# A change to a kernel

A Trainium2 kernel in raw Bass. Each change is traced through the code before it is run; then its result is given, and at the end why.

## The inputs

From the reference program:

~~~python
kernel_name = 'mk_perceiver_d4_seqx_r4_5fe394'
~~~

The reference program's inputs, by name, type and shape:

~~~text
x: float32 [64, 32, 256]
ctx_1024: float32 [64, 257, 256]
fside_BxSxS2_0: float32 [64, 32, 257]
mask_Bx1xS2x1_bk0: bool [64, 1, 257, 1]
L0_xattn_q1W: float32 [256, 256]
L0_xattn_w1W: float32 [256, 256]
L0_xattn_o1W: float32 [256, 256]
L0_xattn_q2W: float32 [256, 256]
L0_xattn_w2W: float32 [256, 256]
L0_xattn_o2W: float32 [256, 256]
L0_xattn_ffW1: float32 [256, 1024]
L0_xattn_ffb1: float32 [1024]
L0_xattn_ffW2: float32 [1024, 256]
L0_xattn_ffb2: float32 [256]
L0_xattn_g1: float32 [256]
L0_xattn_b1: float32 [256]
L0_xattn_g2: float32 [256]
L0_xattn_b2: float32 [256]
L0_xattn_g3: float32 [256]
L0_xattn_b3: float32 [256]
L0_attn_W_qkv: float32 [256, 768]
L0_attn_b_qkv: float32 [768]
L0_attn_W_out: float32 [256, 256]
L0_attn_b_out: float32 [256]
L0_ffn_gate_w: float32 [256, 8]
L0_ffn_gate_b: float32 [8]
L0_ffn_w1: float32 [8, 256, 512]
L0_ffn_b1: float32 [8, 512]
L0_ffn_w2: float32 [8, 512, 256]
L0_ffn_b2: float32 [8, 256]
L1_xattn_w_q: float32 [256, 256]
L1_xattn_w_kv: float32 [256, 512]
L1_xattn_w_proj: float32 [256, 256]
L1_xattn_w_rel: float32 [1, 16]
L1_attn_Wq: float32 [256, 256]
L1_attn_Wv: float32 [256, 256]
L1_attn_q_norm_w: float32 [16, 16]
L1_attn_v_norm_w: float32 [16, 16]
L1_ffn_Wq: float32 [256, 256]
L1_ffn_bq: float32 [256]
L1_ffn_Wk: float32 [256, 256]
L1_ffn_bk: float32 [256]
L1_ffn_Wv: float32 [256, 256]
L1_ffn_bv: float32 [256]
L1_ffn_Wo: float32 [256, 256]
L1_ffn_bo: float32 [256]
L1_ffn_g1: float32 [256]
L1_ffn_be1: float32 [256]
L1_ffn_g2: float32 [256]
L1_ffn_be2: float32 [256]
L1_ffn_Wg: float32 [256, 8]
L1_ffn_bg: float32 [8]
L1_ffn_We: float32 [8, 256, 256]
L1_ffn_bexp: float32 [8, 256]
L2_xattn_w_sim: float32 [768]
L2_xattn_b_sim: float32 [1]
L2_xattn_W_qv: float32 [1024, 256]
L2_xattn_b_qv: float32 [256]
L2_attn_W_Q: float32 [256, 256]
L2_attn_W_K: float32 [256, 256]
L2_attn_W_V: float32 [256, 256]
L2_ffn_W_exp: float32 [256, 1024]
L2_ffn_b_exp: float32 [1024]
L2_ffn_up_weights: float32 [10, 512, 2, 2]
L2_ffn_up_bias: float32 [1024]
L2_ffn_down_weights: float32 [10, 512, 2, 2]
L2_ffn_W_con: float32 [1024, 256]
L2_ffn_b_con: float32 [256]
L2_ffn_down_bias: float32 [256]
L3_xattn_Wq: float32 [256, 256]
L3_xattn_bq: float32 [256]
L3_xattn_Wk: float32 [256, 256]
L3_xattn_bk: float32 [256]
L3_xattn_Wv: float32 [256, 256]
L3_xattn_bv: float32 [256]
L3_xattn_beta_risk: float32 []
L3_xattn_beta_prio: float32 []
L3_xattn_beta_impl: float32 []
L3_attn_q_w: float32 [16, 64, 256]
L3_attn_q_b: float32 [16, 1, 64]
L3_attn_k_w: float32 [16, 64, 256]
L3_attn_k_b: float32 [16, 1, 64]
L3_attn_v_w: float32 [16, 64, 256]
L3_attn_v_b: float32 [16, 1, 64]
L3_attn_l_w: float32 [256, 1024]
L3_attn_l_b: float32 [1, 256]
L3_ffn_Wr: float32 [256, 16]
L3_ffn_Wg: float32 [16, 256, 128]
L3_ffn_Wu: float32 [16, 256, 128]
L3_ffn_Wd: float32 [16, 128, 256]
L3_ffn_Sg: float32 [256, 256]
L3_ffn_Su: float32 [256, 256]
L3_ffn_Sd: float32 [256, 256]
~~~

## The kernel

This version passes the check below. Parts that the changes do not touch are left out, as marked.

~~~python
import concourse.bass as bass
from concourse import mybir
from contextlib import ExitStack, contextmanager
P = 128
D = 256
KC = D // P
B = 64
S = 32
N = B * S
M = 257
BLK = 512
NB = N // BLK
GT = 128
NG = N // GT
KCH = [(0, 128), (128, 128), (256, 1)]
HALF = BLK // 2
START = 1
# ... lines 18 to 23 left out
AX = mybir.AxisListType.X
# ... lines 25 to 27 left out
class Core:
# ... lines 29 to 33 left out
        self.turn = 0
# ... lines 35 to 38 left out
            def _(pool):
                for s in self.banks[0]:
                    pool.sem_inc(s, START)
        self.banks8 = ctx.enter_context(nc.psum_tensor("banks8", [P, 8, BLK], F32))
        self.psum = [self.banks8[:, i, :] for i in range(8)]
        self.x = self.keep("x_T", [P, KC, N])
        self.consts = {name: self.keep(name, list(dram[name].shape)) for name in CONSTS}
        self.ident = self.consts["ident"]
        self.mean_w = self.keep("mean_w", [P, P])
        self.eps = self.keep("eps", [P, 2])
    def keep(self, name, shape, dt=F32):
        return self.ctx.enter_context(self.nc.sbuf_tensor(f"sb_{name}", shape, dt))
@contextmanager
def phase(core, *names):
# ... lines 53 to 59 left out
        def _(pool):
            for s in stale:
                if core.turn:
                    pool.sem_clear(s)
                pool.sem_inc(s, START)
        yield (block, *bank[:len(names)])
    core.turn += 1
def bcast(ap, n, at=1):
    a = ap.unsqueeze(at)
    shape = list(a.shape)
    shape[at] = n
    return a.broadcast_to(shape)
# ... lines 72 to 83 left out
def layer_norm(core, src, dst, scale_shift=None, add=None, jobs=(), mc=KC):
# ... lines 85 to 89 left out
    with ExitStack() as mem:
        def sb(name, shape):
            return mem.enter_context(nc.sbuf_tensor(f"{name}_{core.turn}", shape, F32))
# ... lines 93 to 193 left out
        def _(pool):
            for t in range(NB):
                pool.wait_ge(rstd_ready, START + t + 1)
                if t >= 2:
                    pool.wait_ge(spread, START + t - 1)
                nc.gpsimd.tensor_tensor(diag[:, t % 2, :, :], bcast(core.ident[:, :], 4),
                                        bcast(rstd[:, 4 * t:4 * t + 4], P, 2), ALU.mult).then_inc(diag_ready, 1)
        @block.vector
        def _(dve):
            def centre(t):
                dve.wait_ge(mean_ready, START + t + 1)
                nc.vector.tensor_tensor(cen[:, :, blk(t)], src[:, :, blk(t)], bcast(core.psum[t % 2], KC),
                                        ALU.subtract).then_inc(centred, 1)
            def scale(t):
# ... lines 208 to 238 left out
def linear(core, w, src, dst, bias=None, kind="copy", kc=KC, mc=KC):
    linears(core, (w, src, dst, bias), kind=kind, kc=kc, mc=mc)
def linears(core, *jobs, kind="copy", kc=KC, mc=KC):
# ... lines 242 to 246 left out
    with phase(core, "product_ready", "free_act", "free_dve", "loaded") as (block, ready, free_act, free_dve, loaded):
# ... lines 248 to 262 left out
        def take(eng, which, free):
            eng.sem_inc(free, per)
            for i, (w, src, dst, bias) in enumerate(jobs):
                with eng.Fori(0, NB // unroll) as r:
                    for n in range(unroll * mc):
# ... lines 268 to 271 left out
                        out, got = dst[:, m, blk(r * unroll + u)], core.psum[n][:, :]
# ... lines 273 to 283 left out
            def _(act):
                take(act, 0, free_act)
        @block.vector
        def _(dve):
            take(dve, 1, free_dve)
# ... lines 289 to 292 left out
        def _(sp):
            sp.dma_start(core.x[:, :, :], core.dram["x"].rearrange("(k p) n -> p k n", p=P)).then_inc(loaded, 16)
            for i, (name, tile) in enumerate(core.consts.items()):
                sp.dma_start(tile[:, :], core.dram[name]).then_inc(loaded, 16)
            sp.wait_ge(loaded, START + 16 * (1 + len(core.consts)))
        @block.gpsimd
        def _(pool):
            nc.gpsimd.memset(core.mean_w[:, :], 1.0 / D).then_inc(done, 1)
            nc.gpsimd.memset(core.eps[:, 0:1], 1e-5).then_inc(done, 1)
            nc.gpsimd.memset(core.eps[:, 1:2], 1e-8).then_inc(done, 1)
            pool.wait_ge(done, START + 3)
# ... lines 304 to 306 left out
        def _(sp):
            for tile, source in pairs:
                sp.dma_start(tile, source).then_inc(loaded, 16)
            sp.wait_ge(loaded, START + 16 * len(pairs))
def load_pending(core, block, loaded):
    pairs, core.pending = core.pending, []
    @block.sync
    def _(sp):
        for tile, source in pairs:
            sp.dma_start(tile, source).then_inc(loaded, 16)
        if pairs:
            sp.wait_ge(loaded, START + 16 * len(pairs))
# ... lines 319 to 323 left out
        def _(sp):
            sp.dma_start(chunks(out), src[:, :, :]).then_inc(stored, 16)
            sp.wait_ge(stored, START + 16)
def self_attention(core, kind, still, moving, v, out, chunk_n, scale=1.0, mask=None, residual=False):
# ... lines 328 to 336 left out
    with ExitStack() as mem:
        def sb(name, shape):
            return mem.enter_context(nc.sbuf_tensor(f"{name}_{core.turn}", shape, F32))
# ... lines 340 to 351 left out
        top, neg, total, inv = (sb(n, [P, 4, 4]) for n in ("top", "neg", "total", "inv"))
# ... lines 353 to 362 left out
        v_bank = core.psum[7]
# ... lines 364 to 380 left out
        if seg:
            @block.sync
            def _(sp):
# ... lines 384 to 396 left out
                with sp.Fori(0, NG // 2 - 1) as r:
                    for j in range(2):
# ... lines 399 to 403 left out
                        sp.wait_ge(scores_ready, START + (g + 1) * Q)
# ... lines 405 to 409 left out
                for j in range(2):
                    sp.wait_ge(stored[j], START + 16 * (NG // 2))
            @block.gpsimd
            def _(pool):
# ... lines 414 to 420 left out
                with pool.Fori(0, NG // 2 - 1) as r:
                    for j in range(2):
                        pool.wait_ge(scores_ready, START + (2 * r + j + 1) * Q)
                        stage(2 * r + j + 2, j)
        else:
            @block.gpsimd
            def _(pool):
                def stage(g, j):
                    nc.gpsimd.tensor_copy(v_st[j][:, :, :], v[:, :, blk(g, GT)]).then_inc(v_staged, 1)
                    for c in range(chunk_n):
                        nc.gpsimd.tensor_tensor(
                            a_st[j][:, c * hp:(c + 1) * hp, :], bcast(still[:, c, blk(g, GT)], hp),
                            bcast(heads_of[:, 0:hp], GT, 2), ALU.mult).then_inc(staged, 1)
                stage(0, 0)
                for j in range(2):
                    nc.gpsimd.memset(v_use[j][:, :, :, :], 0.0).then_inc(zeroed, 1)
                stage(1, 1)
                with pool.Fori(0, NG // 2 - 1) as r:
                    for j in range(2):
                        pool.wait_ge(scores_ready, START + (2 * r + j + 1) * Q)
# ... lines 441 to 444 left out
        def _(pe):
            def values(g, j):
                pe.wait_ge(v_staged, START + g + 1)
                pe.wait_ge(v_ready, START + g)
# ... lines 449 to 457 left out
            def scores(g, j, n):
# ... lines 459 to 467 left out
                ins.then_inc(scores_ready, 1)
            def result(g, j, n, last):
# ... lines 470 to 473 left out
                if n == 0:
                    pe.wait_ge(v_ready, START + g + 1)
                for u in range(4 * n, 4 * n + 4):
# ... lines 477 to 479 left out
                    if first:
                        pe.wait_ge(out_taken, START + g * outs + max(0, o - 1))
                        if o == 1 and not (last and g == NG - 1):
                            pe.wait_ge(v_ready, START + g + 2)
# ... lines 484 to 487 left out
                    else:
                        h = u % hp
                        at = o * hp * (P + dh) + h * P
# ... lines 491 to 494 left out
                    if done:
                        ins.then_inc(out_ready, 1)
# ... lines 497 to 516 left out
        def _(act):
            def values(g, j):
# ... lines 519 to 525 left out
                ins.then_inc(v_ready, 1)
# ... lines 527 to 530 left out
            def exps(g, j, n):
                act.wait_ge(negated, START + g * Q + n + 1)
                sl = slot(j, n)
                for u in range(4):
                    ins = nc.scalar.activation(p[:, sl, u, :], s[:, sl, u, :], ACT.Exp, bias=neg[:, sl, u:u + 1],
                                               scale=scale, accum_out=total[:, sl, u:u + 1])
                ins.then_inc(exped, 1)
# ... lines 538 to 552 left out
            else:
                act.wait_ge(zeroed, START + 2)
# ... lines 555 to 562 left out
        def _(dve):
            def mask_quad(g, j, n):
                dve.wait_ge(scores_ready, START + g * Q + n + 1)
                sl = slot(j, n)
                sc = core.psum[sl].rearrange("p (u w) -> p u w", u=4)
# ... lines 568 to 571 left out
                nc.vector.tensor_tensor(s[:, sl, :, :], sc, bcast(mask[:, :], 4), ALU.add).then_inc(masked, 1)
                dve.wait_ge(masked, START + g * Q + n + 1)
                nc.vector.tensor_reduce(top[:, sl, :], s[:, sl, :, :], AX, ALU.max).then_inc(topped, 1)
                dve.wait_ge(topped, START + g * Q + n + 1)
                nc.vector.tensor_scalar(neg[:, sl, :], top[:, sl, :], -scale, None, ALU.mult)\
                  .then_inc(negated, 1)
            def norm(g, j, n):
                sl = slot(j, n)
                dve.wait_ge(exped, START + g * Q + n + 1)
                nc.vector.reciprocal(inv[:, sl, :], total[:, sl, :]).then_inc(inverted, 1)
                dve.wait_ge(inverted, START + g * Q + n + 1)
                nc.vector.tensor_tensor(p[:, sl, :, :], p[:, sl, :, :], bcast(inv[:, sl, :], P, 2), ALU.mult)\
                  .then_inc(normed, 1)
            def take(g, j, o):
                dve.wait_ge(out_ready, START + g * outs + o + 1)
                bank = core.psum[6 + o % 2]
                if seg:
                    if o == 0:
                        dve.wait_ge(stored[j], START + (g - j) * 8)
                    nc.vector.tensor_copy(
                        o_e[j][:, :, 32 * o:32 * o + 32].rearrange("e s (u t) -> e u s t", u=4),
                        bank[0:16, :].rearrange("e (u s t) -> e u s t", u=4, t=8)).then_inc(out_taken, 1)
                elif residual:
                    nc.vector.tensor_tensor(out[:, o, blk(g, GT)], out[:, o, blk(g, GT)], bank[:, 0:GT], ALU.add)\
                      .then_inc(out_taken, 1)
                else:
                    nc.vector.tensor_copy(out[:, o, blk(g, GT)], bank[:, 0:GT]).then_inc(out_taken, 1)
            def step(i, j, n, last):
                later = ahead(i, j, n, 2, last)
                if later:
                    mask_quad(*later)
                later = ahead(i, j, n, 1, last)
                if softmax and later:
                    norm(*later)
                for o in finished(n):
                    take(i, j, o)
            for m in range(2):
                mask_quad(m // Q, m // Q % 2, m % Q)
# ... lines 610 to 615 stand in the diff
        def sb(name, *shape):
            return [mem.enter_context(nc.sbuf_tensor(f"{name}{j}_{core.turn}", list(shape), F32)) for j in range(2)]
        v_tok, s, p, pt = sb("v_tok", P, 4, D), sb("s", P, 4, P), sb("p", P, 4, P), sb("pt", P, 4, P)
        top, neg, total, inv = (sb(n, P, 4) for n in ("top", "neg", "total", "inv"))
        (block, v_made, v_ready, scores_ready, masked, topped, negated, exped, inverted, normed, p_turned,
         pt_ready, out_ready, out_taken, loaded) = mem.enter_context(
            phase(core, "v_made", "v_ready", "scores_ready", "masked", "topped", "negated", "exped", "inverted",
                  "normed", "p_turned", "pt_ready", "out_ready", "out_taken", "loaded"))
        load_pending(core, block, loaded)
        def tokens(t, u):
            return slice(t * BLK + u * P, t * BLK + (u + 1) * P)
        @block.tensor
        def _(pe):
            def scores(t):
                if t >= 2:
                    pe.wait_ge(masked, START + t - 1)
                for u in range(4):
                    for c in range(KC):
                        ins = pe.matmul(core.psum[t % 2][:, u * P:(u + 1) * P], q[:, c, tokens(t, u)],
                                        k[:, c, tokens(t, u)], start=(c == 0), stop=(c == KC - 1))
                ins.then_inc(scores_ready, 1)
            def values(t):
                if t >= 1:
                    pe.wait_ge(v_ready, START + t)
                for u in range(4):
                    for c in range(KC):
                        ins = pe.matmul(core.psum[4 + u // 2][:, u % 2 * D:(u % 2 + 1) * D], x[:, c, tokens(t, u)],
                                        wv[:, c, :], start=(c == 0), stop=(c == KC - 1))
                ins.then_inc(v_made, 1)
            def result(t):
                pe.wait_ge(normed, START + t + 1)
# ... lines 647 to 655 left out
                pe.wait_ge(v_ready, START + t + 1)
# ... lines 657 to 662 left out
                ins.then_inc(out_ready, 1)
# ... lines 664 to 669 left out
        def _(act):
            def exps(t):
# ... lines 672 to 678 left out
                ins.then_inc(exped, 1)
            def values(t):
                act.wait_ge(v_made, START + t + 1)
                if t >= 2:
                    act.wait_ge(out_ready, START + t - 1)
                nc.scalar.copy(v_tok[t % 2][:, :, :], core.banks8[:, 4:6, :].rearrange("p b (u f) -> p (b u) f", u=2))\
                  .then_inc(v_ready, 1)
# ... lines 686 to 697 left out
        def _(dve):
            def softmax(t):
                dve.wait_ge(scores_ready, START + t + 1)
                if t >= 2:
                    dve.wait_ge(exped, START + t - 1)
                j = t % 2
                nc.vector.tensor_tensor(s[j][:, :, :], core.psum[j].rearrange("p (u w) -> p u w", u=4),
                                        bcast(mask[:, :], 4), ALU.add).then_inc(masked, 1)
                dve.wait_ge(masked, START + t + 1)
                nc.vector.tensor_reduce(top[j][:, :], s[j][:, :, :], AX, ALU.max).then_inc(topped, 1)
                dve.wait_ge(topped, START + t + 1)
                nc.vector.tensor_scalar(neg[j][:, :], top[j][:, :], -scale, None, ALU.mult).then_inc(negated, 1)
            def norm(t):
                dve.wait_ge(exped, START + t + 1)
                j = t % 2
                nc.vector.reciprocal(inv[j][:, :], total[j][:, :]).then_inc(inverted, 1)
                dve.wait_ge(inverted, START + t + 1)
                nc.vector.tensor_tensor(p[j][:, :, :], p[j][:, :, :], bcast(inv[j][:, :], P, 2), ALU.mult)\
                  .then_inc(normed, 1)
# ... lines 717 to 719 left out
            for t in range(NB):
# ... lines 721 to 724 left out
                dve.wait_ge(out_ready, START + t + 1)
                nc.vector.tensor_tensor(out[:, :, blk(t)], out[:, :, blk(t)], core.banks8[:, 6:8, :], ALU.add)\
                  .then_inc(out_taken, 1)
def tail_values(core, wv, tails):
    nc = core.nc
    with ExitStack() as mem:
        last = mem.enter_context(nc.sbuf_tensor(f"last_{core.turn}", [P, KC, B], F32))
        v = mem.enter_context(nc.sbuf_tensor(f"v_last_{core.turn}", [B, D], F32))
        block, loaded, made, taken, kept = mem.enter_context(phase(core, "loaded", "made", "taken", "kept"))
        @block.sync
        def _(sp):
            sp.dma_start(last[:, :, :], chunks(core.dram["ctx_last_t"])).then_inc(loaded, 16)
            sp.wait_ge(taken, START + 1)
            sp.dma_start(tails, v[:, :]).then_inc(kept, 16)
            sp.wait_ge(kept, START + 16)
        @block.tensor
        def _(pe):
            pe.wait_ge(loaded, START + 16)
            for k in range(KC):
                ins = pe.matmul(core.psum[0][0:B, 0:D], last[:, k, :], wv[:, k, :], start=(k == 0),
                                stop=(k == KC - 1))
            ins.then_inc(made, 1)
        @block.vector
        def _(dve):
            dve.wait_ge(made, START + 1)
            nc.vector.tensor_copy(v[:, :], core.psum[0][0:B, 0:D]).then_inc(taken, 1)
def cross_attention(core, q, wk, wv, out, ctx_t, tails, mask=None, rel=None):
    nc = core.nc
    SC = 0.25
    masked = mask is not None
    with ExitStack() as mem:
        def sb(name, shape, dt=F32):
            return mem.enter_context(nc.sbuf_tensor(f"{name}_{core.turn}", shape, dt))
# ... lines 758 to 773 left out
        top, neg, total, inv = (sb(n, [P, 4]) for n in ("top", "neg", "total", "inv"))
# ... lines 775 to 794 left out
        def _(sp):
# ... lines 796 to 800 left out
            def fetch_tail(b, j):
                sp.dma_start(v_last[j][:, :], tails[bass.ds(b, 1), :].broadcast_to([P, D])).then_inc(tail_in[j], 16)
# ... lines 803 to 805 left out
            with sp.Fori(0, B // 2 - 1) as r:
                for j in range(2):
# ... lines 808 to 811 left out
                    else:
                        sp.wait_ge(v_made, START + 2 * r + j + 1)
# ... lines 814 to 819 left out
        def _(pool):
            def pad(b, j):
                for c in range(KC):
                    nc.gpsimd.tensor_tensor(q_pad[j][:, c * 8:c * 8 + 8, :], bcast(q[:, c, blk(b, S)], 8),
                                            bcast(core.consts["head_of_8"][:, :], S, 2), ALU.mult)\
                      .then_inc(padded, 1)
# ... lines 826 to 837 left out
            def prepare(b, j):
                pool.wait_ge(inverted, START + 2 * b + 2)
                pool.wait_ge(tail_in[j], of_parity(b, j, 16))
                pool.wait_ge(owned, START + b)
                nc.gpsimd.tensor_tensor(last_part[:, :, :], v_last[j][:, :].rearrange("p (n f) -> p n f", n=4),
                                        bcast(p_last[:, :], 64, 2), ALU.mult).then_inc(prepared, 1)
                nc.gpsimd.tensor_tensor(own_inv[:, :, :], bcast(core.consts["own_head"][:, :], 4),
                                        bcast(inv[:, :], 64, 2), ALU.mult).then_inc(prepared, 1)
# ... lines 846 to 858 left out
        def _(pe):
# ... lines 860 to 866 left out
            def values(b, j):
# ... lines 868 to 880 left out
            def scores(b, j):
# ... lines 882 to 892 left out
            def turn(b, ahead):
                pe.wait_ge(exped, START + b + 1)
                pe.wait_ge(k_ready, START + b + 1 + min(ahead, 1))
                for c in range(2):
                    for n in range(4):
                        ins = pe.transpose(banks[:, 4 + c, n * P:(n + 1) * P], p[:, n, c * P:(c + 1) * P],
                                           core.ident[:, :])
                ins.then_inc(p_turned, 1)
# ... lines 901 to 939 left out
        def _(act):
# ... lines 941 to 943 left out
            def exps(b):
                act.wait_ge(p_turned, START + b)
                act.wait_ge(inverted, START + 2 * b)
                for h, (n0, n1) in enumerate(halves):
                    act.wait_ge(negated, START + 2 * b + h + 1)
                    for n in range(n0, n1):
                        ins = nc.scalar.activation(p[:, n, :], s[:, n, :], ACT.Exp, bias=neg[:, n:n + 1],
                                                   scale=SC if rel is None else 1.0, accum_out=total[:, n:n + 1])
# ... lines 952 to 964 left out
            def values(b, j):
                act.wait_ge(v_made, START + b + 1)
                nc.scalar.copy(v_tok[j][:, :, :], banks[:, 6, :].rearrange("p (c f) -> p c f", c=2))\
                  .then_inc(v_ready, 1)
# ... lines 969 to 1018 left out
def cross_single(core, q, out, ctx_t, ctx_rows, row_w, row_src, row_bias, phi=None, phi_w=None, tops=None):
    nc = core.nc
    CONST = BLK - 1
    with ExitStack() as mem:
        def sb(name, *shape):
            return [mem.enter_context(nc.sbuf_tensor(f"{name}{j}_{core.turn}", list(shape), F32)) for j in range(2)]
# ... lines 1025 to 1029 left out
        top, neg, total, inv, const = (sb(n, P, 1) for n in ("top", "neg", "total", "inv", "const"))
# ... lines 1031 to 1093 left out
        def _(pe):
            def scores(g, j):
# ... lines 1096 to 1107 left out
            def turn(g, j):
                pe.wait_ge(normed, START + g + 1)
                if not isinstance(g, int) or g >= 2:
                    pe.wait_ge(pt_ready, START + g - 1)
                for c in range(2):
                    pe.transpose(banks[:, 2 + j, c * P:(c + 1) * P], p[j][:, c * P:(c + 1) * P], core.ident[:, :])
                pe.transpose(banks[0:4, 2 + j, 2 * P:3 * P], p_last[j][:, :], core.ident[:, :])\
                  .then_inc(p_turned, 1)
            def result(g, j):
# ... lines 1117 to 1144 left out
        def _(act):
            def exps(g, j):
                act.wait_ge(negated, START + g + 1)
                if not isinstance(g, int) or g >= 2:
                    act.wait_ge(p_turned, START + g - 1)
                nc.scalar.activation(p[j][:, :], s[j][:, :], ACT.Exp, bias=neg[j][:, 0:1],
                                     accum_out=total[j][:, 0:1]).then_inc(exped, 1)
            def turned(g, j):
# ... lines 1153 to 1214 left out
def gates(core, x, parts, w, bias, gate_rows, experts, shared=0, aside=()):
    nc = core.nc
    E = experts
    with ExitStack() as mem:
        def sb(name, shape, dt=F32):
            return mem.enter_context(nc.sbuf_tensor(f"{name}_{core.turn}", shape, dt))
        z, e = sb("z", [P, NG, E]), sb("e", [P, NG, E])
        top, total, inv = (sb(n, [P, NG]) for n in ("top", "total", "inv"))
        best, which = sb("best", [P, NG, 8]), sb("which", [P, NG, 8], U32)
        at = sb("at", [P, NG, 8])
# ... lines 1225 to 1228 left out
        (block, logits_ready, step, exped, found, turned, taken, kept, filled, aside_done, highs) = mem.enter_context(
            phase(core, "logits_ready", "step", "exped", "found", "turned", "taken", "kept", "filled",
                  "aside_done", "highs"))
# ... lines 1232 to 1244 left out
        def _(act):
            for t in range(NB):
                nc.scalar.copy(parts[0][:, :, blk(t)], x[:, :, blk(t)]).then_inc(highs, 1)
            act.wait_ge(step, START + 3)
            nc.scalar.activation(e[:, :, :], z[:, :, :], ACT.Exp).then_inc(exped, 1)
        @block.gpsimd
        def _(pool):
            nc.gpsimd.memset(ones[:, :], 1.0).then_inc(filled, 1)
            for n, f in enumerate(aside):
                f().then_inc(aside_done, 1)
            if aside:
                pool.wait_ge(aside_done, START + len(aside))
        @block.sync
        def _(sp):
            sp.wait_ge(filled, START + 1)
            sp.wait_ge(taken, START + 1)
            sp.dma_start(gate_rows[0:E, :], gate_t[:, :]).then_inc(kept, 16)
            for j in range(shared):
                sp.dma_start(gate_rows[E + j:E + j + 1, :], ones[:, :]).then_inc(kept, 16)
            sp.wait_ge(kept, START + 16 * (1 + shared))
# ... lines 1265 to 1301 left out
def experts_sum(core, kind, x, acc, gate_rows, experts, w1, w2, b1=None, b2=None, hidden=None,
# ... lines 1303 to 1306 left out
    with ExitStack() as mem:
        def sb(name, shape, dt=F32):
            return mem.enter_context(nc.sbuf_tensor(f"{name}_{core.turn}", shape, dt))
# ... lines 1310 to 1503 left out
def rms_norm(core, t, w):
    nc = core.nc
    with ExitStack() as mem:
        def sb(name, shape):
            return mem.enter_context(nc.sbuf_tensor(f"{name}_{core.turn}", shape, F32))
        sq, std, inv = sb("sq", [P, 2, KC, BLK]), sb("std", [P, 2, KC, BLK]), sb("inv", [P, 2, KC, BLK])
        block, squared, mean_ready, std_ready, inverted, done = mem.enter_context(
            phase(core, "squared", "mean_ready", "std_ready", "inverted", "done"))
        @block.gpsimd
        def _(pool):
            for n in range(NB):
                if n >= 2:
                    pool.wait_ge(mean_ready, START + n - 1)
                nc.gpsimd.tensor_tensor(sq[:, n % 2, :, :], t[:, :, blk(n)], t[:, :, blk(n)], ALU.mult)\
                  .then_inc(squared, 1)
        @block.tensor
        def _(pe):
            for n in range(NB):
                pe.wait_ge(squared, START + n + 1)
                if n >= 2:
                    pe.wait_ge(std_ready, START + n - 1)
                for k in range(KC):
                    ins = pe.matmul(core.psum[2 * (n % 2) + k], core.consts["same_head"][:, :],
                                    sq[:, n % 2, k, :], start=True, stop=True)
                ins.then_inc(mean_ready, 1)
        @block.scalar
        def _(act):
            for n in range(NB):
                act.wait_ge(mean_ready, START + n + 1)
                if n >= 2:
                    act.wait_ge(inverted, START + n - 1)
                nc.scalar.activation(std[:, n % 2, :, :], core.banks8[:, 2 * (n % 2):2 * (n % 2) + 2, :], ACT.Sqrt,
                                     bias=core.eps[:, 1:2]).then_inc(std_ready, 1)
        @block.vector
        def _(dve):
            for n in range(NB):
                dve.wait_ge(std_ready, START + n + 1)
                nc.vector.reciprocal(inv[:, n % 2, :, :], std[:, n % 2, :, :]).then_inc(inverted, 1)
                dve.wait_ge(inverted, START + n + 1)
                dve.wait_ge(squared, START + n + 1)
                for k in range(KC):
                    nc.vector.scalar_tensor_tensor(out=t[:, k, blk(n)], in0=inv[:, n % 2, k, :],
                                                   scalar=w[:, k:k + 1], in1=t[:, k, blk(n)], op0=ALU.mult,
                                                   op1=ALU.mult).then_inc(done, 1)
# ... lines 1548 to 1550 left out
        def _(dve):
            for n, f in enumerate(steps):
                f().then_inc(step, 1)
                dve.wait_ge(step, START + n + 1)
class Butterfly:
    HIDDEN, STAGES = 4 * D, 10
    def __init__(self, core, mem, name, stage_w, backwards, source, result, row_source=None, row_result=None):
        self.core, self.stage_w, self.backwards = core, stage_w, backwards
        self.source, self.result, self.row_source, self.row_result = source, result, row_source, row_result
        def sb(n, *shape):
            return mem.enter_context(core.nc.sbuf_tensor(f"{name}_{n}", list(shape), F32))
# ... lines 1562 to 1567 left out
        self.stage_in0, self.stage_in1, self.step, self.source_in, self.kept = (
            core.ctx.enter_context(core.nc.semaphore(f"{name}_{n}"))
# ... lines 1570 to 1582 left out
    def stage(self, eng, ops, n):
# ... lines 1584 to 1586 left out
        wv = self.sw[n % 2][:, :].rearrange("p (b s q) -> p b s q", s=half, q=4)
        both = []
# ... lines 1589 to 1597 left out
        for a, b, ww, tt in both:
            for i, (q, which) in enumerate(terms):
                ops.tensor_tensor(tt[i].rearrange("p (b s) -> p b s", s=half), (a, b)[which], ww[:, :, :, q],
                                  ALU.mult).then_inc(self.step, 1)
# ... lines 1602 to 1608 left out
    def keep_result(self, queue):
        queue.wait_ge(self.step, self.STAGES * self.per_stage())
        queue.dma_start(chunks(self.result), self.w[:, :, :]).then_inc(self.kept, 16)
        if self.row is not None:
            queue.dma_start(self.row_result, self.row[:, :]).then_inc(self.kept, 16)
        queue.wait_ge(self.kept, 16 * self.n_in)
def turn_weights(core, src, dst, row=None, row_dst=None):
    nc = core.nc
    with phase(core, "turned", "taken") as (block, turned, taken):
        @block.tensor
        def _(pe):
# ... lines 1620 to 1627 left out
            ins.then_inc(turned, 1)
        @block.vector
        def _(dve):
            dve.wait_ge(turned, START + 1)
            for half in range(2):
                nc.vector.tensor_copy(dst[:, 4 * half:4 * half + 4, :],
                                      core.banks8[:, 0:4, half * D:(half + 1) * D]).then_inc(taken, 1)
            if row is not None:
                nc.vector.tensor_copy(row_dst[:, :], core.psum[4][:, 0:8]).then_inc(taken, 1)
def context_mean(core, x, tops, mixed, product):
    nc = core.nc
    nb = BLK // S
    with ExitStack() as mem:
        def sb(name, shape):
            return mem.enter_context(nc.sbuf_tensor(f"{name}_{core.turn}", shape, F32))
        diag = sb("diag", [P, 4, P])
        z, e = sb("z", [P, nb, S]), sb("e", [P, nb, S])
        top, total, inv = (sb(n, [P, nb]) for n in ("top", "total", "inv"))
        wx, bar = sb("wx", [P, KC, BLK]), sb("bar", [P, KC * nb])
        block, diag_ready, spread, centred, exped, step, product_made = mem.enter_context(
            phase(core, "diag_ready", "spread", "centred", "exped", "step", "product_made"))
        @block.tensor
        def _(pe):
            for t in range(NB):
                pe.wait_ge(diag_ready, START + t + 1)
                pe.matmul(core.psum[t], core.consts["ones"][:, :], diag[:, :, :].rearrange("p g w -> p (g w)"),
                          start=True, stop=True).then_inc(spread, 1)
        @block.gpsimd
        def _(pool):
            for t in range(NB):
                if t >= 1:
                    pool.wait_ge(spread, START + t)
                nc.gpsimd.tensor_tensor(diag[:, :, :], bcast(core.ident[:, :], 4),
                                        bcast(tops[:, 4 * t:4 * t + 4], P, 2), ALU.mult).then_inc(diag_ready, 1)
# ... lines 1662 to 1665 left out
        def _(act):
            for t in range(NB):
                act.wait_ge(centred, START + t + 1)
                nc.scalar.activation(e[:, :, :], z[:, :, :], ACT.Exp).then_inc(exped, 1)
        @block.vector
        def _(dve):
# ... lines 1672 to 1677 left out
            for t in range(NB):
# ... lines 1679 to 1681 left out
                nc.vector.tensor_tensor(z[:, :, :], m, bcast(top[:, :], S, 2), ALU.subtract).then_inc(centred, 1)
                dve.wait_ge(exped, START + t + 1)
# ... lines 1684 to 1695 left out
def perceiver(nc, dram, out, scratch, first=0, layers=12):
    with ExitStack() as ctx:
        core = Core(nc, ctx, dram)
# ... lines 1699 to 1701 left out
        for step in steps[first:layers]:
            with ExitStack() as mem:
                turn = core.turn
                def sb(name, *shape, dt=F32):
                    return mem.enter_context(nc.sbuf_tensor(f"{name}_{turn}", list(shape), dt))
                step(core, sb, scratch)
        store(core, core.x, out)
def weights(core, sb, layer, mats, vecs=()):
    got, pairs = [], []
    for name in mats:
        d = core.dram[f"{layer}_{name}"]
        tile = sb(name, P, d.shape[0] // P, d.shape[1])
        pairs.append((tile[:, :, :], chunks(d)))
        got.append(tile)
    for name in vecs:
        d = core.dram[f"{layer}_{name}"]
        tile = sb(name, P, d.shape[1])
        pairs.append((tile[:, :], d if d.shape[0] == P else d.broadcast_to([P, d.shape[1]])))
        got.append(tile)
    core.pending += pairs
    return got
def split_tiles(core, sb):
    return sb("x_high", P, KC, N, dt=F32R), sb("x_low", P, KC, N, dt=F32R)
def l0_xattn(core, sb, scratch):
    q1, k1, o1, q2, k2, o2, f1, f2, fb1, fb2, g1, b1, g2, b2, g3, b3 = weights(
        core, sb, "L0_xattn", ["q1W", "w1W", "o1W", "q2W", "w2W", "o2W", "ffW1", "ffW2"],
# ... lines 1728 to 1734 stand in the diff
    tail_values(core, k2, scratch["tails"])
    cross_attention(core, q, k2, None, o, core.dram["ctx_t"], scratch["tails"], mask=core.dram["mask"])
    linear(core, o2, o, xn, kind="residual")
    layer_norm(core, xn, xn, (g2, b2))
    with ExitStack() as mem:
        d = core.dram
        down = Butterfly(core, mem, "down", d["L2_ffn_down_weights"], True, d["L2_ffn_W_con_t"], scratch["w_down"])
        mlp(core, xn, f1, fb1, f2, fb2, xn, aside=down)
    layer_norm(core, xn, core.x, (g3, b3), add=core.x)
def mlp(core, x, w1, b1, w2, b2, out, aside=None):
    nc = core.nc
    HC = 8
    with ExitStack() as mem:
        h = mem.enter_context(nc.sbuf_tensor(f"h_{core.turn}", [P, 2, HC, BLK], F32))
        block, h_made, h_ready, y_made, y_taken = mem.enter_context(
            phase(core, "h_made", "h_ready", "y_made", "y_taken"))
        if aside:
            @block.sync
            def _(sp):
                aside.fetch_source(sp)
                for n in range(aside.STAGES):
                    if n >= 2:
                        sp.wait_ge(aside.step, (n - 1) * aside.per_stage())
                    aside.fetch_stage(sp, n)
                aside.keep_result(sp)
# ... lines 1760 to 1785 left out
        def _(act):
            for t in range(NB):
                for m in range(HC):
                    act.wait_ge(h_made, START + t * HC + m + 1)
                    if t >= 2:
                        act.wait_ge(y_made, START + (t - 1) * KC)
                    nc.scalar.activation(h[:, t % 2, m, :], core.psum[m % 4], ACT.Gelu, bias=b1[:, m:m + 1])\
                      .then_inc(h_ready, 1)
# ... lines 1794 to 1809 left out
def l0_attn(core, sb, scratch):
    wqkv, wo, bqkv, bo = weights(core, sb, "L0_attn", ["W_qkv", "W_out"], ["b_qkv", "b_out"])
# ... lines 1812 to 1814 left out
        xn = mem.enter_context(nc.sbuf_tensor("seg_xn", [P, KC, N], F32))
        qkv = mem.enter_context(nc.sbuf_tensor("seg_qkv", [P, 6, N], F32))
        layer_norm(core, core.x, xn, jobs=((wqkv, qkv, bqkv),), mc=6)
# ... lines 1818 to 1821 left out
    linear(core, wo, o, core.x, bias=bo, kind="residual")
def l0_ffn(core, sb, scratch):
# ... lines 1824 to 1826 left out
    with ExitStack() as mem:
        xn = mem.enter_context(core.nc.sbuf_tensor("l0_ffn_xn", [P, KC, N], F32))
        layer_norm(core, core.x, xn)
        gates(core, xn, parts, gw, gb, scratch["gates"], 8)
    with ExitStack() as mem:
        up = Butterfly(core, mem, "up", d["L2_ffn_up_weights"], False, d["L2_ffn_W_exp"], scratch["w_up"],
                       d["L2_ffn_b_exp"], scratch["b_up"])
        experts_sum(core, "relu", parts, core.x, scratch["gates"], 8, d["L0_ffn_w1"], d["L0_ffn_w2"], d["L0_ffn_b1"],
                    d["L0_ffn_b2"], hidden=512, aside=up)
def l1_xattn(core, sb, scratch):
    nc = core.nc
    wq, wk, wv, wo, w_rel = weights(core, sb, "L1_xattn", ["w_q", "w_k", "w_v", "w_proj"], ["w_rel"])
    xn, q, o, rel = sb("xn", P, KC, N), sb("q", P, KC, N), sb("o", P, KC, N), sb("rel", P, 4, M)
    layer_norm(core, core.x, xn, jobs=((wq, q, None),))
    elementwise(core, *[lambda n=n: nc.vector.tensor_scalar(rel[:, n, :], core.consts["positions"][:, :],
                                                            w_rel[:, n:n + 1], None, ALU.mult) for n in range(4)])
    tail_values(core, wv, scratch["tails"])
    cross_attention(core, q, wk, wv, o, core.dram["ctx_t"], scratch["tails"], rel=rel)
    linear(core, wo, o, core.x, kind="residual")
def l1_attn(core, sb, scratch):
    wq, wv, qw, vw = weights(core, sb, "L1_attn", ["Wq", "Wv"], ["q_norm_w", "v_norm_w"])
    xn, q, v = (sb(n, P, KC, N) for n in ("xn", "q", "v"))
    layer_norm(core, core.x, xn, jobs=((wq, q, None), (wv, v, None)))
    rms_norm(core, q, qw)
    rms_norm(core, v, vw)
    self_attention(core, "linear", q, xn, v, core.x, KC, mask=core.consts["mask_lower"], residual=True)
def l1_ffn(core, sb, scratch):
    nc = core.nc
# ... lines 1855 to 1864 stand in the diff
    gates(core, xn, parts, wg, bg, scratch["gates"], 8,
          aside=(lambda: nc.gpsimd.memset(k[:, :, :], 0.0),
                 lambda: nc.gpsimd.tensor_tensor(core.x[:, :, :], core.x[:, :, :], xn[:, :, :], ALU.add)))
    experts_sum(core, "plain", parts, k, scratch["gates"], 8, d["L1_ffn_We"], None, b2=d["L1_ffn_bexp"])
    layer_norm(core, k, core.x, (g2, be2), add=core.x)
def l2_xattn(core, sb, scratch):
    nc = core.nc
    wqv, w_sim, b_sim, bqv = weights(core, sb, "L2_xattn", ["W_qv"], ["w_sim", "b_sim", "b_qv"])
    xn, q, hat, mixed, tops = (sb("xn", P, KC, N), sb("q", P, KC, N), sb("hat", P, KC, N),
                               sb("mixed", P, KC, N), sb("tops", P, NG))
    d = core.dram
    layer_norm(core, core.x, xn)
    elementwise(core, *[lambda k=k: nc.vector.tensor_scalar(q[:, k, :], xn[:, k, :], w_sim[:, 4 + k:5 + k],
                                                            w_sim[:, 2 + k:3 + k], ALU.mult, ALU.add)
                        for k in range(KC)])
    cross_single(core, q, hat, d["ctx_t"], d["ctx"], w_sim, xn, b_sim[:, 0:1], tops=tops)
    context_mean(core, xn, tops, mixed, (q, hat, xn))
    linear(core, wqv, (xn, hat, q, mixed), core.x, bias=bqv, kind="residual", kc=8)
def l2_attn(core, sb, scratch):
    wq, wk, wv = weights(core, sb, "L2_attn", ["W_Q", "W_K", "W_V"])
    xn, q, k = (sb(n, P, KC, N) for n in ("xn", "q", "k"))
    layer_norm(core, core.x, xn, jobs=((wq, q, None), (wk, k, None)))
    single_attention(core, q, k, xn, wv, core.x, D ** -0.5, core.consts["mask_causal"])
def l2_ffn(core, sb, scratch):
    nc = core.nc
    up_bias, b_con, down_bias = weights(core, sb, "L2_ffn", [], ["up_bias", "b_con", "down_bias"])
    w_up, w_con_t, row = sb("w_up", P, KC, 4 * D), sb("w_con_t", P, KC, 4 * D), sb("row", 1, 4 * D)
    xn, w_down, hb = sb("xn", P, KC, N), sb("w_down", P, 8, D), sb("hb", P, 8)
# ... lines 1893 to 1899 left out
def l3_xattn(core, sb, scratch):
    nc = core.nc
    wq, wk, wv, bq, bk, bv, betas = weights(core, sb, "L3_xattn", ["Wq", "Wk", "Wv"], ["bq", "bk", "bv", "betas"])
    xn, q, qk, o, phi_w, zero = (sb("xn", P, KC, N), sb("q", P, KC, N), sb("qk", P, KC, N), sb("o", P, KC, N),
                                 sb("phi_w", P, 1), sb("zero", P, 1))
    d = core.dram
    layer_norm(core, core.x, xn, jobs=((wq, q, bq),))
# ... lines 1907 to 1912 left out
    linear(core, wv, o, core.x, bias=bv, kind="residual")
def l3_attn(core, sb, scratch):
    lb, bq, bk, bv = weights(core, sb, "L3_attn", [], ["l_b", "q_b", "k_b", "v_b"])
    d = core.dram
    wq, wk, wv = (sb(n, P, KC, 512) for n in ("wq", "wk", "wv"))
# ... lines 1918 to 1922 left out
    xn = sb("xn", P, KC, N)
    q, k, v = (sb(n, P, 4, N) for n in ("q", "k", "v"))
    for half in range(2):
        jobs = [(w, t, b[:, 4 * half:4 * half + 4]) for w, b, t in ((wq, bq, q), (wk, bk, k), (wv, bv, v))]
# ... lines 1927 to 1939 left out
    xn, no_bias = sb("xn", P, KC, N), sb("no_bias", P, 16)
# ... lines 1941 to 1945 left out
def shape_constants():
    import numpy as np
    f, r = np.float32, np.arange(128)
    same = r[:, None] // 32 == r[None, :] // 32
    lower = same & (r[:, None] >= r[None, :])
    seg, tok = r // 8, r % 8
    at = tok % 2 * 16 + seg
# ... lines 1953 to 2059 left out
~~~

## The check

Each version is built for the chip and then run in the instruction-level simulator with its race detector on. The run must end, and the outputs must be finite and agree with the reference within bounds. A version can fail by a data race, a semaphore race, a deadlock, NaN or inf, wrong values, a read of memory that it has not written, or a refusal by the build. The simulator fills memory that was never written with NaN and refuses most reads of bytes that still belong to an earlier tile.

## Change 1, to the kernel above

~~~diff
--- before.py
+++ after.py
@@ -610,6 +610,160 @@
             if softmax:
                 norm(0, 0, 0)
             rounds(dve, step)
+def heads_attention(core, q, k, out, scale, x=None, wv=None):
+    nc = core.nc
+    QUADS, DH = 4, 16
+    with ExitStack() as mem:
+        def sb(name, *shape):
+            return [mem.enter_context(nc.sbuf_tensor(f"{name}{j}_{core.turn}", list(shape), F32)) for j in range(2)]
+        k_pad = sb("k_pad", P, KC, 4, 8, S)
+        v_own = sb("v_own", P, 16, 4, DH + 1)
+        s, p, turned_p = sb("s", P, 16, S), sb("p", P, 16, S), sb("turned_p", P, 16, S)
+        top, inv, o_tok = sb("top", P, 16), sb("inv", P, QUADS, 4), sb("o_tok", P, 4, 2 * S)
+        (block, padded, zeroed, scores_ready, topped, centred, exped, turned, v_made, v_ready, out_ready,
+         inverted, normed, kept) = mem.enter_context(
+            phase(core, "padded", "zeroed", "scores_ready", "topped", "centred", "exped", "turned", "v_made",
+                  "v_ready", "out_ready", "inverted", "normed", "kept"))
+        s_bank, v_bank, o_bank = (lambda g: core.psum[g % 2], lambda g: core.psum[2 + g % 2],
+                                  lambda g: core.psum[4 + g % 2])
+        def tokens(g, b=None):
+            return slice(g * GT, (g + 1) * GT) if b is None else slice(g * GT + b * S, g * GT + (b + 1) * S)
+        def place(h):
+            return h % 8 // 2, 2 * (h // 8) + h % 2
+        @block.gpsimd
+        def _(pool):
+            def pad(g):
+                if g >= 2:
+                    pool.wait_ge(scores_ready, START + g - 1)
+                for c in range(KC):
+                    nc.gpsimd.tensor_tensor(
+                        k_pad[g % 2][:, c, :, :, :], bcast(k[:, c, tokens(g)].rearrange("p (b s) -> p b s", s=S), 8, 2),
+                        bcast(bcast(core.consts["head_of_8"][:, :], 4), S, 3), ALU.mult).then_inc(padded, 1)
+            pad(0)
+            for j in range(2):
+                nc.gpsimd.memset(v_own[j][:, :, :, :], 0.0).then_inc(zeroed, 1)
+            pool.wait_ge(zeroed, START + 2)
+            for j in range(2):
+                for b in range(4):
+                    nc.gpsimd.memset(v_own[j][b * S:(b + 1) * S, :, b, DH:DH + 1], 1.0).then_inc(zeroed, 1)
+            pool.wait_ge(zeroed, START + 10)
+            for g in range(1, NG):
+                pad(g)
+        @block.tensor
+        def _(pe):
+            def scores(g):
+                pe.wait_ge(padded, START + KC * (g + 1))
+                if g >= 2:
+                    pe.wait_ge(centred, START + g - 1)
+                for c in range(KC):
+                    for b in range(4):
+                        ins = pe.matmul(s_bank(g)[b * S:(b + 1) * S, c * 8 * S:(c + 1) * 8 * S],
+                                        q[:, c, tokens(g, b)],
+                                        k_pad[g % 2][:, c, b, :, :].rearrange("p h s -> p (h s)"), start=True, stop=True)
+                ins.then_inc(scores_ready, 1)
+            def values(g):
+                if g >= 2:
+                    pe.wait_ge(v_ready, START + g - 1)
+                for c in range(KC):
+                    if wv is None:
+                        ins = pe.transpose(v_bank(g)[:, c * P:(c + 1) * P], k[:, c, tokens(g)], core.ident[:, :])
+                    else:
+                        ins = pe.matmul(v_bank(g)[:, 0:D], x[:, c, tokens(g)], wv[:, c, :], start=(c == 0),
+                                        stop=(c == KC - 1))
+                ins.then_inc(v_made, 1)
+            def result(g):
+                pe.wait_ge(turned, START + g + 1)
+                pe.wait_ge(v_ready, START + g + 1)
+                if g >= 2:
+                    pe.wait_ge(normed, START + g - 1)
+                for n in range(QUADS):
+                    for at in range(4):
+                        h = n // 2 * 8 + at * 2 + n % 2
+                        ins = pe.matmul(o_bank(g)[at * S:(at + 1) * S, n * 68:(n + 1) * 68],
+                                        turned_p[g % 2][:, h, :],
+                                        v_own[g % 2][:, h, :, :].rearrange("p b f -> p (b f)"), start=True, stop=True)
+                ins.then_inc(out_ready, 1)
+            for g in range(2):
+                scores(g)
+                values(g)
+            for g in range(NG):
+                result(g)
+                if g + 2 < NG:
+                    scores(g + 2)
+                    values(g + 2)
+        @block.scalar
+        def _(act):
+            def own_values(g):
+                act.wait_ge(v_made, START + g + 1)
+                if g >= 2:
+                    act.wait_ge(out_ready, START + g - 1)
+                for b in range(4):
+                    ins = nc.scalar.copy(v_own[g % 2][b * S:(b + 1) * S, :, b, 0:DH],
+                                         v_bank(g)[b * S:(b + 1) * S, 0:D].rearrange("p (h f) -> p h f", h=16))
+                ins.then_inc(v_ready, 1)
+            def exps(g):
+                act.wait_ge(centred, START + g + 1)
+                if g >= 2:
+                    act.wait_ge(turned, START + g - 1)
+                nc.scalar.activation(p[g % 2][:, :, :], s[g % 2][:, :, :], ACT.Exp, scale=scale).then_inc(exped, 1)
+            act.wait_ge(zeroed, START + 10)
+            exps(0)
+            own_values(0)
+            exps(1)
+            own_values(1)
+            for g in range(2, NG):
+                exps(g)
+                own_values(g)
+        @block.vector
+        def _(dve):
+            def centre(g):
+                dve.wait_ge(scores_ready, START + g + 1)
+                if g >= 2:
+                    dve.wait_ge(exped, START + g - 1)
+                sc = s_bank(g).rearrange("p (h s) -> p h s", s=S)
+                nc.vector.tensor_reduce(top[g % 2][:, :], sc, AX, ALU.max).then_inc(topped, 1)
+                dve.wait_ge(topped, START + g + 1)
+                nc.vector.tensor_tensor(s[g % 2][:, :, :], sc, bcast(top[g % 2][:, :], S, 2), ALU.subtract)\
+                  .then_inc(centred, 1)
+            def turn(g):
+                dve.wait_ge(exped, START + g + 1)
+                if g >= 2:
+                    dve.wait_ge(out_ready, START + g - 1)
+                nc.vector.transpose(turned_p[g % 2][:, :, :].rearrange("p h s -> p (h s)"),
+                                    p[g % 2][:, :, :].rearrange("p h s -> p (h s)")).then_inc(turned, 1)
+            def norm(g):
+                dve.wait_ge(out_ready, START + g + 1)
+                got = o_bank(g)[:, 0:QUADS * 68].rearrange("p (n b f) -> p n b f", n=QUADS, b=4)
+                nc.vector.reciprocal(inv[g % 2][:, :, :], got[:, :, :, DH]).then_inc(inverted, 1)
+                dve.wait_ge(inverted, START + g + 1)
+                nc.vector.tensor_tensor(o_tok[g % 2][:, :, :].rearrange("p b (n f) -> p n b f", f=DH),
+                                        got[:, :, :, 0:DH], bcast(inv[g % 2][:, :, :], DH, 3), ALU.mult)\
+                  .then_inc(normed, 1)
+                dve.wait_ge(normed, START + g + 1)
+                for m in range(KC):
+                    nc.vector.transpose(out[:, m, tokens(g)].rearrange("p (b s) -> p b s", s=S),
+                                        o_tok[g % 2][:, :, m * S:(m + 1) * S]).then_inc(kept, 1)
+            centre(0)
+            centre(1)
+            for g in range(NG):
+                turn(g)
+                if g + 2 < NG:
+                    centre(g + 2)
+                norm(g)
+def fold_bias(core, w, inner, outer):
+    nc = core.nc
+    with phase(core, "made", "added") as (block, made, added):
+        @block.tensor
+        def _(pe):
+            for m in range(KC):
+                for k in range(KC):
+                    ins = pe.matmul(core.psum[7][:, m:m + 1], w[:, k, m * P:(m + 1) * P], inner[:, k:k + 1],
+                                    start=(k == 0), stop=(k == KC - 1))
+            ins.then_inc(made, 1)
+        @block.vector
+        def _(dve):
+            dve.wait_ge(made, START + 1)
+            nc.vector.tensor_tensor(outer[:, :], core.psum[7][:, 0:KC], outer[:, :], ALU.add).then_inc(added, 1)
 def single_attention(core, q, k, x, wv, out, scale, mask):
     nc = core.nc
     with ExitStack() as mem:
@@ -1728,7 +1882,7 @@
         ["ffb1", "ffb2", "g1", "b1", "g2", "b2", "g3", "b3"])
     xn, q, k, o = (sb(n, P, KC, N) for n in ("xn", "q", "k", "o"))
     layer_norm(core, core.x, xn, jobs=((q1, q, None), (k1, k, None)))
-    self_attention(core, "heads", q, k, k, o, KC, 0.25, core.consts["mask_block"])
+    heads_attention(core, q, k, o, 0.25)
     linear(core, o1, o, xn, kind="residual")
     layer_norm(core, xn, xn, (g1, b1))
     linear(core, q2, xn, q)
@@ -1855,10 +2009,11 @@
     wq, wk, wv, wo, wg, bq, bk, bv, bo, g1, be1, g2, be2, bg = weights(
         core, sb, "L1_ffn", ["Wq", "Wk", "Wv", "Wo", "Wg"],
         ["bq", "bk", "bv", "bo", "g1", "be1", "g2", "be2", "bg"])
-    xn, q, k, v, o = (sb(n, P, KC, N) for n in ("xn", "q", "k", "v", "o"))
+    xn, q, k, o = (sb(n, P, KC, N) for n in ("xn", "q", "k", "o"))
     d = core.dram
-    layer_norm(core, core.x, xn, jobs=((wq, q, bq), (wk, k, bk), (wv, v, bv)))
-    self_attention(core, "heads", q, k, v, o, KC, 0.25, core.consts["mask_block"])
+    layer_norm(core, core.x, xn, jobs=((wq, q, bq), (wk, k, bk)))
+    fold_bias(core, wo, bv, bo)
+    heads_attention(core, q, k, o, 0.25, x=xn, wv=wv)
     linear(core, wo, o, q, bias=bo)
     layer_norm(core, q, xn, (g1, be1), add=xn)
     parts = split_tiles(core, sb)
~~~

### Trace

1. Hunks in order.
 - Hunk 1 adds `heads_attention`. It has 13 semaphores, paired SBUF tiles (`k_pad`, `v_own`, `s`, `p`, `turned_p`, `top`, `inv`, `o_tok`), and PSUM banks 0/1 (scores), 2/3 (values) and 4/5 (results).
 - It also adds `fold_bias`, with semaphores `made` and `added` and bank 7, columns 0 and 1.
 - Hunk 2 replaces the call in `l0_xattn`, with values equal to k.
 - Hunk 3, in `l1_ffn`, drops `v` and its projection, folds `bv` into `bo` and passes `x=xn, wv=wv`.

2. Semaphores and space. The unpacked list and the name list both hold 13 entries in the same order. `single_attention` takes 14 from a bank, so 13 exist. The new tiles take 2·8192 + 2·4352 + 6·2048 bytes plus about 1.2 KiB, roughly 38 KiB per partition. `l1_ffn` loses one 16 KiB tile. The replaced phase's tiles are partly left out, so the exact total cannot be formed.

3. `pad(g)` shapes. `k[:, c, tokens(g)]` becomes [P,4,32], then [P,4,8,32]. `head_of_8` is used in `cross_attention` as [P,8] spread to [P,8,S]. Here it becomes [P,4,8], then [P,4,8,32]. The output `k_pad[..][:, c, :, :, :]` is [P,4,8,32]. All three agree, lie in SBUF, and step partitions only in dim 0. GpSimd touches no PSUM.

4. `k_pad` reuse. For g=2, `pool.wait_ge(scores_ready, START + 1)` needs scores(0), the last reader of slot 0. For g=15 it needs START+14, which is scores(13), slot 1. PE waits for `padded` at START+2(g+1): 2, 4, ..., 32 above START, two increments per pad. Closed.

5. `zeroed`. Two full memsets give START+2, which Pool waits for before the 8 memsets of ones. That respects the Trainium skill's GPSIMD warning that consecutive Pool instructions do not order the cores. The 8 writes touch disjoint places and end at START+10. ACT waits for START+10 before its first `own_values`. Every later copy writes `0:DH`, so column 16 keeps its ones and the off-block zeros stay.

6. Score values. Matmul (c,b) has lhsT q [128,32], rhs [128,256], output partitions 32b..32b+31 and columns 256c..256c+255. Each is one 32-partition column tile starting at 0/32/64/96, as the tensor engine page of the Trainium skill allows. Does the second start in a bank × quadrant spoil the first? Only bits are cleared, and each output is one complete matmul that adds nothing, so its data stays. Row (b,query), column (head,key) receives the 16 channels of that head. Queries meet only keys of their own 32-token group, which stands in for `mask_block`.

7. `centre(g)`. The reduce takes PSUM [P,16,32] to [P,16]. `dve.wait_ge(topped, START + g + 1)` precedes the subtraction that reads it, so the same-engine read after write is guarded. The subtraction has one PSUM input. Slot s[g%2] was read by exps(g-2), and `exped` START+g-1 covers it. The same wait proves the old `top` was consumed, since exps(g-2) waited for `centred`. Bank g%2 is refilled only after `centred` START+g-1, behind both reads.

8. exps and turn. exps(g) overwrites p[g%2] after `turned` START+g-1, which is turn(g-2). turn(g) overwrites `turned_p` after `out_ready` START+g-1, which is result(g-2). Is a [128,512] Vector transpose what the next step needs? The Trainium skill says the engine transposes each 32×32 block independently. Hence turned_p[(b,key), h, query] = p[(b,query), h, key], which is the lhsT wanted.

9. values. With `wv is None`, two transposes fill columns 0..255 of bank 2+g%2 with k by token. Otherwise two matmuls accumulate x[128,128] by wv[128,256], first one start. The bank is refilled after `v_ready` START+g-1. ACT's four copies have matching shapes [32,16,16]; the last carries the increment, and the queue is strict FIFO. `v_own` is overwritten after `out_ready` START+g-1.

10. result. For query rows and h, the rhs is [128,68]. Since v_own[(b',key),h,b,:] is nonzero only at b'=b, column (b,f) sums the keys of group b, and f=16 gives the softmax denominator. The largest exponential is 1, so the denominator is at least 1 and the reciprocal is finite. Columns reach 4·68=272, inside one bank. Bank 4+g%2 is reused after `normed` START+g-1, past both PSUM reads of norm(g-2).

11. Channel map. h = n//2·8 + 2·at + n%2. `o_tok` holds (b, n·16+f); transpose m takes columns 32m..32m+31, where j=(n%2)·16+f and n//2=m. The destination is partition 32·at+j of chunk m. Head h's channel inside its chunk is (2·at+n%2)·16+f = 32·at+j. They match, and token column b·32+query matches too. Both operands are [P,4,32] with rows of exactly one block, though `o_tok` steps 64 between blocks. Whether the builder takes that 3-D form is not stated by the Trainium skill; taken as a stream, it yields blocks in order.

12. `o_tok` reuse: norm(g) writes slot g%2, which the transposes of g-2 read, and nothing waits on `kept`. Is this a race? Both are on the Vector engine, and this is a write after a read. The Trainium skill warns about read after write. Between them lie turn(g-1), centre(g+1) where g + 1 < NG, all of norm(g-1), whose own waits on Vector completions pass, turn(g) and, where g + 2 < NG, centre(g+2). DVE's wait for `normed` of g-1 comes after the older transposes in a FIFO queue. Closed. `rms_norm` reuses `inv` in the same shape. `inv` here is covered by DVE's earlier wait on `normed`.

13. Deadlock walk.
 - PE issues scores and values 0 and 1. DVE runs centre 0 and 1. ACT runs exps and own 0 and 1.
 - DVE turn(0) lets PE run result(0). scores(2) needs `centred` START+1 and `padded` START+6; Pool's pad(2) needs scores(0). Then centre(2) and norm(0) pass.
 - Middle, g=7: result(7) needs turn(7), own(7) and norm(5). PE's scores(9) follows it, and DVE issues centre(9) only after turn(7). No cycle.
 - ACT's exps(9) needs centre(9) and turn(7); own(9) needs values(9) and result(7).
 - Last, g=15: no further scores, and norm(15) waits for result(15). Ends.

14. Semaphore identity. Within its phase, each semaphore has one producing engine issuing in order. `kept` and `added` are never waited on, as `done` in `rms_norm` and `taken` in `turn_weights` are not. The clearing lines for stale semaphores are partly left out.

15. `fold_bias`. w[:, k, m·128..] against inner[:, k:k+1] gives [128,1] at column m of bank 7. Column 1's start clears bits only after column 0 is complete. DVE waits for `made`, then adds [P,2] to `bo` elementwise in place; a single PSUM input is legal. `bo` is a `core.pending` tile. `layer_norm` precedes and its jobs need the same pending weights; its loading line is left out. Softmax weights sum to 1, so attention(v)+bv through Wo gives Wo·bv+bo, which `linear` then applies once.

16. Remaining callers. `o` is fully written, 2 chunks × 16 groups × 128 tokens, before `linear` reads it. In `l1_ffn`, `xn` is unchanged until the later `layer_norm`. No printed read of the removed `v` remains in `l1_ffn`; `place` is unused and harmless.

17. Weighing. No fault was met. The riskiest access is norm's 3-D block transpose out of `o_tok`, closed on ordering by `dve.wait_ge(normed, START + g + 1)` and on content by step 11. What remains is operand acceptance by the builder and unprinted space. The forecast is a pass.

Verdict before the run: it passes the check (chance of passing: 84 in 100).

### Result

The version passed the check. It also gave the right result on a Trainium2 chip.

## Why change 1 passed

A near version failed with a data race:

~~~text
RaceCondition: Serialization hazard (Pool instruction with Q7 core 0 writing SBUF partitions 32-47 then Pool instruction with Q7 core 2 writing SBUF partitions 32-47): the earlier instruction is Pool instruction #22 and engine Pool is only synchronized with Pool instructions through #16 when the current instruction issues; two Q7 cores both reading, or both writing, the same 16 SBUF partitions at the same time can corrupt data and hang the Pool engine (seen on trn2 hardware). Make the Pool engine wait for the earlier instruction's completion before it issues the current one.
Earlier instruction:
[cut]
~~~

From that version to this one:

~~~diff
--- before.py
+++ after.py
@@ -647,4 +647,5 @@
                 for b in range(4):
                     nc.gpsimd.memset(v_own[j][b * S:(b + 1) * S, :, b, DH:DH + 1], 1.0).then_inc(zeroed, 1)
+            pool.wait_ge(zeroed, START + 10)
             for g in range(1, NG):
                 pad(g)
~~~

The place that could most easily have broken is Pool's move from the small memsets to `pad(1)`. The settled rule counts a Pool instruction's Q7 cores from its operand's start partition. The memset on `v_own[j][b * S:(b + 1) * S, ...]` with b = 1 starts at partition 32, so its core 0 writes partitions 32-47. `pad(g)` writes `k_pad` from partition 0, so core 2 writes 32-47. A core moves on alone, so the two can overlap even though the tiles differ.

`pool.wait_ge(zeroed, START + 10)` before `for g in range(1, NG):` holds `pad(1)` until two full memsets and eight small ones have completed. The `scores_ready` wait in `pad` does not help: it is absent at g = 1.

The near version lacks only that line. Its message names core 0 and then core 2, both writing 32-47; the pair is likely a b = 1 memset and the first tensor_tensor of `pad(1)`. That two cores both reading, or both writing, the same 16 partitions are a hazard comes from the message.

The opposite transition, from full memsets to small ones, is held by `pool.wait_ge(zeroed, START + 2)`. `pad(0)` and the full memsets start at partition 0, so each core keeps its own partitions. The eight small memsets change start only together with their partitions, so no two cores share any.

The trace in hindsight. The forecast was right, but the trace did not reach the deciding hazard. Step 5 covered only the wait at START+2 with the GPSIMD warning and named ACT's wait for START+10. It never tested the small memsets against `pad(1)`, nor credited Pool's own wait.

Step 2 is false: the remaining tiles are "about 1.2 KiB"; the pairs `top`, `inv` and `o_tok` take 128 + 128 + 2048 = 2304 bytes, 2.25 KiB.

Step 17 is false in "The riskiest access is norm's 3-D block transpose"; the near run puts the risk in Pool's change of start partition.

The result settles the doubts left open there: the builder accepts the 3-D transpose and the tiles fit. Steps 2, 14 and 15 rested partly on left-out lines for space, semaphore clearing and weight loading.

To carry over. When a change puts Pool instructions with different start partitions next to each other, map each Q7 core from each operand's start, and check that Pool waits for the earlier ones wherever two cores meet on the same 16 partitions, even in unrelated tiles.
